# A change to a kernel

A Trainium2 kernel in Tile. Each change is traced through the code before it is run; then its result is given, and at the end why.

## The inputs

From the reference program:

~~~python
kernel_name = 'mk_gnn_preln_d1_gnn_r8_57709c'
_drawn_inputs = setup_inputs
def setup_inputs(seed: int=0):
    np.random.seed(seed)
    _w = jnp.asarray
    def _rec_inputs():
        import jax
        import jax.numpy as jnp
        _gk = jax.random.key(seed)
        x = -0.0003713 + 1 * jax.random.normal(jax.random.fold_in(_gk, 1), (12500, 128), jnp.float32)
        src = jax.random.randint(jax.random.fold_in(_gk, 2), (200000,), 0, 12500, jnp.int32)
        dst = jax.random.randint(jax.random.fold_in(_gk, 3), (200000,), 0, 12500, jnp.int32)
        _o = jnp.argsort(dst, stable=True)
        src = src[_o]
        dst = dst[_o]
        return (x, src, dst)
    x, src, dst = _rec_inputs()
    def _L0_gnn_setup():
        import jax, jax.numpy as jnp
        import numpy as np
        N, E, D, H = (12500, 75000, 128, 512)
        key = jax.random.key(seed)
        ks = jax.random.split(key, 9)
        s = 0.05
        return {'z': jax.random.normal(ks[0], (N, D), dtype=jnp.float32), 'edge_index': jax.random.randint(ks[1], (2, E), 0, N, dtype=jnp.int64), 'Wg': jax.random.normal(ks[2], (D, D), dtype=jnp.float32) * s, 'Ws': jax.random.normal(ks[3], (D, D), dtype=jnp.float32) * s, 'bg': jnp.zeros((D,), dtype=jnp.float32), 'W1': jax.random.normal(ks[4], (D, H), dtype=jnp.float32) * s, 'b1': jnp.zeros((H,), dtype=jnp.float32), 'W2': jax.random.normal(ks[5], (H, H), dtype=jnp.float32) * s, 'b2': jnp.zeros((H,), dtype=jnp.float32), 'W3': jax.random.normal(ks[6], (H, D), dtype=jnp.float32) * s, 'b3': jnp.zeros((D,), dtype=jnp.float32)}
    _L0_gnn_all = _L0_gnn_setup()
    _L0_gnn_in = {k: v for k, v in _L0_gnn_all.items() if k in ('Wg', 'Ws', 'bg', 'W1', 'b1', 'W2', 'b2', 'W3', 'b3')}
    del _L0_gnn_all
    return {'x': x, 'src': src, 'dst': dst, 'L0_gnn_Wg': _L0_gnn_in['Wg'], 'L0_gnn_Ws': _L0_gnn_in['Ws'], 'L0_gnn_bg': _L0_gnn_in['bg'], 'L0_gnn_W1': _L0_gnn_in['W1'], 'L0_gnn_b1': _L0_gnn_in['b1'], 'L0_gnn_W2': _L0_gnn_in['W2'], 'L0_gnn_b2': _L0_gnn_in['b2'], 'L0_gnn_W3': _L0_gnn_in['W3'], 'L0_gnn_b3': _L0_gnn_in['b3']}
def setup_inputs(seed=0):
    import zlib
    import numpy as np
    out = dict(_drawn_inputs(seed))
    spreads = {'L0_gnn_bg': (0.0, 0.1),
     'L0_gnn_b1': (0.0, 0.1),
     'L0_gnn_b2': (0.0, 0.1),
     'L0_gnn_b3': (0.0, 0.1)}
    factors = {}
    for name, (base, spread) in spreads.items():
        noise = np.random.default_rng([zlib.crc32(name.encode()), seed]).standard_normal(out[name].shape)
        drawn = base * np.exp(spread * noise) if base else spread * noise
        out[name] = jnp.asarray(drawn.astype(out[name].dtype))
    for name, factor in factors.items():
        out[name] = (out[name] * factor).astype(out[name].dtype)
    return out
~~~

## The kernel

This version passes the check below. Parts that the changes do not touch are left out, as marked.

~~~python
from contextlib import ExitStack
import concourse.bass as bass
import concourse.tile as tile
from concourse import mybir
from concourse._compat import with_exitstack
F32 = mybir.dt.float32
BF16 = mybir.dt.bfloat16
I32 = mybir.dt.int32
U8 = mybir.dt.uint8
AF = mybir.ActivationFunctionType
ALU = mybir.AluOpType
AX = mybir.AxisListType
PSUM = bass.MemoryType.PSUM
P = 128
EPS = 1e-5
CPR = 16
BLK = 512
PIECE = 10
GRP = 8
NRAW = 10
RAW0 = 256
STEP = 112
AHEAD = 24
LATE = 28
LEAD = 16
QUICK = 1312
SPREAD = 8
EVERY = 4
AT = 3
SHARES = 22, 90, 94
FROM, UNTIL = 104, 1540
SBUFS = 4
MARGIN = 18
TOGETHER = 4
LOADS = 32, 16, 16
TAB_AT = 17728
WINDOWS = ((0, 144), (1496, 88), (1536, 56), (1552, 40))
W_RAW = 160
W = 24
W_MAX = max(W_RAW, *(w for _, w in WINDOWS))
TILE_EVERY = 14
PAST = 255
MAY_BE_OFF = 240
SEEN = 656
TOLD = 14
EARLY = 3
NCOPY = 4
GPIECE = 16
GAHEAD = 3
def windowed(ctx, tc, x, src, dst, Wg, Ws, bg, W1, b1, W2, b2, W3, b3, out, flag):
    nc = tc.nc
    N, D = x.shape
    (E,) = src.shape
    H = W1.shape[1]
    HM = H // P
    NT = -(-N // P)
    NP = NT * P
    ROW = CPR * P
    NROW = -(-E // ROW)
    FULL = E // ROW
    REST = E - FULL * ROW
    NCH = -(-E // P)
    LAST = E - (NCH - 1) * P
    NCOL = NROW * CPR
# ... lines 65 to 68 left out
    def raw(c):
        return RAW0 <= c < RAW1 and (c - RAW0) % STEP < GRP
    def first(w, span=per):
        return (span - w) // 2
    def window(c):
        if raw(c):
            return per * (c - c % GRP) + first(W_RAW, per * GRP), W_RAW
        w = [w for c0, w in WINDOWS if c0 <= c][-1]
        return per * c + first(w), w
    each = E // N
    spans = [(first(W_RAW, per * GRP) - per * GRP, W_RAW + per * GRP), *((first(w) - per, w + per) for _, w in WINDOWS)]
    off = max(max(-f, f + w) for f, w in spans)
    ahead_of = P + MAY_BE_OFF
    past_end = P * (each + 1) + SEEN
    pad_dst = 2 * N // (PAST + 1) * (PAST + 1) + PAST
    assert each * N == E and pad_dst >= 2 * N - PAST and 0 < NT * P - N < P
    under, over = off + -(-ahead_of // each), off + -(-(SEEN - MAY_BE_OFF) // each)
    assert off + max(under, over) <= PAST
    assert all(under <= n <= N - over or n % (PAST + 1) != PAST for n in range(N))
    lanes = ([], [], [])
    slots = [c for c in range(AT, NCH, EVERY) if FROM <= c < UNTIL and not raw(c)]
    owed = [0.5 * n for n in SHARES] + [0.5 * (len(slots) - sum(SHARES))]
    for c in slots:
        owed = [o + n for o, n in zip(owed, [*SHARES, len(slots) - sum(SHARES)])]
        kind = max(range(4), key=lambda k: owed[k])
        owed[kind] -= len(slots)
        if kind < 3:
            lanes[kind].append(c)
    apart = sum(lanes, [])
    blocks, n = [], 0
    for w in [BLK] * (N // BLK - 1) + [BLK // 2] + [P] * 2 + [P - 16]:
        blocks.append((n, w))
        n += w
    blocks.append((n, N - n))
    assert 0 < N - n <= P
    dram = ctx.enter_context(tc.tile_pool(name="dram", bufs=1, space=bass.MemoryType.DRAM))
    const = ctx.enter_context(tc.tile_pool(name="const", bufs=1))
    raws = ctx.enter_context(tc.tile_pool(name="raws", bufs=1))
    rows_in = ctx.enter_context(tc.tile_pool(name="rows_in", bufs=AHEAD))
    rows_one = ctx.enter_context(tc.tile_pool(name="rows_one", bufs=SBUFS))
    ps_c = ctx.enter_context(tc.tile_pool(name="ps_c", bufs=1, space=PSUM))
    ps_a = ctx.enter_context(tc.tile_pool(name="ps_a", bufs=2, space=PSUM))
    ps_m = ctx.enter_context(tc.tile_pool(name="ps_m", bufs=3, space=PSUM))
    ps_b = ctx.enter_context(tc.tile_pool(name="ps_b", bufs=1, space=PSUM))
    ps_t = ctx.enter_context(tc.tile_pool(name="ps_t", bufs=1, space=PSUM))
    rsrc = const.tile([P, NRAW, GRP], I32, name="rsrc")
    rdst = const.tile([P, NRAW, GRP], I32, name="rdst")
# ... lines 116 to 119 left out
    setup = tc.tile_pool(name="setup", bufs=1)
    sp = setup.__enter__()
    jp = sp.tile([P, P], I32, name="jp")
    nc.gpsimd.iota(jp, pattern=[[1, P]], base=0, channel_multiplier=-1)
    lane_i = sp.tile([P, W_MAX], I32, name="lane_i")
    nc.gpsimd.iota(lane_i, pattern=[[1, W_MAX]], base=0, channel_multiplier=0)
    chunk_i = sp.tile([NROW, CPR], I32, name="chunk_i")
    nc.gpsimd.iota(chunk_i, pattern=[[1, CPR]], base=0, channel_multiplier=CPR)
    raw_i = sp.tile([P, NRAW], I32, name="raw_i")
    nc.gpsimd.iota(raw_i, pattern=[[per * STEP, NRAW]], base=window(RAW0)[0], channel_multiplier=0)
    raw_rows = []
    for g in range(NRAW):
        t = raws.tile([P, GRP, D], F32, name=f"raw{g}")
        for j in range(GRP):
# ... lines 134 to 136 left out
            )
        raw_rows.append(t)
    ident = const.tile([P, P], F32, name="ident")
    nc.vector.tensor_scalar(ident, jp, 0.0, None, op0=ALU.is_equal)
    eps = const.tile([P, 1], F32, name="eps")
    nc.vector.memset(eps, EPS)
    shared = ps_c.tile([P, BLK], F32, name="shared")
    lane = shared[:, :W_MAX]
    stats_raw = shared[:, BLK - 2 * NRAW * GRP :].rearrange("p (s c) -> p s c", s=2)
    assert W_MAX + 2 * NRAW * GRP <= BLK
    nc.vector.tensor_copy(lane, lane_i)
    def flat(t):
        return t.rearrange("p a b -> p (a b)")
    htab = dram.tile([NP, D], F32, name="htab")
    bytes_at = dram.tile([ahead_of + NROW * ROW + past_end], U8, name="bytes_at")
    tab = const.tile([P, NP], F32, name="tab")
    scol = const.tile([P, NCOL], I32, name="scol")
    ROWB = 4 * D
    places = [const.tile([NROW, CPR // EVERY, P], I32, name=f"place{i}") for i in range(2)]
    dloc = const.tile([P, NCOL], F32, name="dloc")
    OHS = 5
    oh_bufs = [const.tile([P, GRP, W], F32, name=f"oh{i}") for i in range(OHS)]
    near = const.tile([P, NRAW, GRP], F32, name="near")
    degs = const.tile([P, NT], F32, name="degs")
    found = const.tile([P, NT], F32, name="found")
    firsts = const.tile([NROW, CPR], F32, name="firsts")
    bases = const.tile([NROW, CPR], I32, name="bases")
    zeros = const.tile([P, P], BF16, name="zeros")
    nc.vector.memset(zeros, 0.0)
    begins = const.tile([1, NT], I32, name="begins")
    parity = const.tile([P, 2], F32, name="parity")
    for i in range(2):
        nc.vector.tensor_scalar(parity[:, i : i + 1], jp[:, :1], -1.0, float(i * P), op0=ALU.mult, op1=ALU.add)
    def spread(f, k):
        return f[:, :, None].to_broadcast([P, k, D])
    def centre(pool, xt, k, stats, bufs=2):
        nc.vector.tensor_reduce(stats[:, 0], xt, AX.X, ALU.add)
        nc.vector.scalar_tensor_tensor(xt, spread(stats[:, 0], k), -1.0 / D, xt, op0=ALU.mult, op1=ALU.add)
        sq = (pool.tile([P, PIECE, D], F32, name="sq") if bufs > 1 else pool.tile([P, GRP, W_RAW], F32, name="ohr", bufs=1)[:, :, :D])[:, :k]
        if bufs > 1:
            nc.scalar.activation(sq, xt, AF.Square)
        else:
            nc.vector.tensor_tensor(sq, xt, xt, op=ALU.mult)
        nc.vector.tensor_reduce(stats[:, 1], sq, AX.X, ALU.add)
    def factors(stats):
        nc.scalar.activation(stats[:, 1], stats[:, 1], AF.Sqrt, bias=eps, scale=1.0 / D)
        nc.vector.reciprocal(stats[:, 1], stats[:, 1])
    def scale(h, xt, k, stats):
        nc.vector.scalar_tensor_tensor(h, xt, 0.0, spread(stats[:, 1], k), op0=ALU.max, op1=ALU.mult)
    with tc.tile_pool(name="ln", bufs=2) as ln:
        def indices(name, a, pad, keep):
            r = sp.tile([NROW, ROW], I32, name="idx_raw")
# ... lines 189 to 201 left out
            else:
                r8 = sp.tile([NROW, ROW], U8, name="r8")
                nc.scalar.copy(r8, r.bitcast(U8).rearrange("r (e b) -> r e b", b=4)[:, :, 0])
                end = ahead_of + NROW * ROW
                nc.scalar.dma_start(bytes_at[ahead_of:end].rearrange("(r e) -> r e", e=ROW), r8)
                past = sp.tile([1, max(ahead_of, past_end)], U8, name="past")
# ... lines 208 to 210 left out
            rf = sp.tile([NROW, ROW], F32, name="idx_f")
            nc.vector.tensor_copy(rf, r)
            if name == "dst":
                by_chunk = rf.rearrange("r (q p) -> r q p", p=P)
                nc.vector.tensor_copy(firsts, by_chunk[:, :, 0])
                base = sp.tile([NROW, CPR], F32, name="base")
                nc.vector.tensor_tensor(base, firsts, lo, op=ALU.max)
                nc.vector.tensor_tensor(base, base, hi, op=ALU.min)
                nc.vector.tensor_copy(bases, base)
                nc.vector.tensor_tensor(
                    by_chunk, by_chunk, base[:, :, None].to_broadcast([NROW, CPR, P]), op=ALU.subtract
                )
            for q0 in range(0, CPR, 4):
                p = ps_m.tile([P, 4, P], F32, name="pm")
                for q in range(4):
                    nc.tensor.transpose(p[:, q, :NROW], rf[:, (q0 + q) * P : (q0 + q + 1) * P], ident[:NROW, :NROW])
                keep(q0, p[:, :, :NROW].rearrange("p q r -> p r q"))
        def by_row(t):
            return t.rearrange("p (r q) -> p r q", q=CPR)
        def keep_src(q0, p):
            nc.vector.tensor_copy(by_row(scol)[:, :, q0 : q0 + 4], p)
        def keep_dst(q0, p):
            nc.vector.tensor_copy(by_row(dloc)[:, :, q0 : q0 + 4], p)
        pieces = [(0, 4), (4, PIECE - 4)] + [(t, min(PIECE, NT - t)) for t in range(PIECE, NT, PIECE)]
        for i, (t0, k) in enumerate(pieces):
            xt = ln.tile([P, PIECE, D], F32, name="xt", bufs=3)
            whole = min(N - t0 * P, k * P) // P
            rest = min(N - t0 * P, k * P) - whole * P
            if rest:
                nc.vector.memset(xt[:, whole, :], 0.0)
            nc.sync.dma_start(xt[:, :whole, :], x[t0 * P : (t0 + whole) * P, :].rearrange("(t p) d -> p t d", p=P))
            if rest:
                nc.sync.dma_start(xt[:rest, whole, :], x[(t0 + whole) * P : N, :])
            if i == 1:
                indices("src", src, 0, keep_src)
            stats = ps_a.tile([P, BLK], F32, name="agg")[:, : 2 * k].rearrange("p (s t) -> p s t", s=2)
            xt = xt[:, :k]
            centre(ln, xt, k, stats)
            factors(stats)
            h = ln.tile([P, PIECE, D], F32, name="h", bufs=2)
            scale(h[:, :k], xt, k, stats)
            nc.sync.dma_start(htab[t0 * P : (t0 + k) * P, :].rearrange("(t p) d -> p t d", p=P), h[:, :k])
        number = sp.tile([NROW, CPR], F32, name="number")
        nc.vector.tensor_copy(number, chunk_i)
        lo, hi, more = (sp.tile([NROW, CPR], F32, name=n) for n in ("lo", "hi", "more"))
        w0 = WINDOWS[0][1]
        for t, off in ((lo, first(w0)), (hi, first(w0) + w0 - W)):
            nc.vector.tensor_scalar(t, number, float(per), float(off), op0=ALU.mult, op1=ALU.add)
        for (_, w0), (c0, w) in zip(WINDOWS, WINDOWS[1:]):
            for t, off in ((lo, first(w) - first(w0)), (hi, first(w) + w - first(w0) - w0)):
                nc.vector.tensor_scalar(more, number, float(c0), float(off), op0=ALU.is_ge, op1=ALU.mult)
                nc.vector.tensor_tensor(t, t, more, op=ALU.add)
        nc.vector.tensor_scalar(lo, lo, 0.0, None, op0=ALU.max)
        nc.vector.tensor_scalar(hi, hi, float(N - W), None, op0=ALU.min)
        indices("dst", dst, pad_dst, keep_dst)
        steps = dloc[:, RAW0:RAW1].rearrange("p (u k) -> p u k", k=STEP)
# ... lines 267 to 271 left out
    wg = const.tile([P, D], F32, name="wg")
    nc.scalar.dma_start(wg, Wg)
    ws = const.tile([P, D], F32, name="ws")
    nc.scalar.dma_start(ws, Ws)
    w1 = const.tile([P, H], F32, name="w1")
    nc.scalar.dma_start(w1, W1)
    w2 = const.tile([P, HM, H], F32, name="w2")
    nc.scalar.dma_start(w2, W2.rearrange("(k p) f -> p k f", p=P))
    w3 = const.tile([P, HM, D], F32, name="w3")
    nc.scalar.dma_start(w3, W3.rearrange("(k p) f -> p k f", p=P))
    bgc = const.tile([P, 1], F32, name="bgc")
    nc.scalar.dma_start(bgc, bg.rearrange("(p o) -> p o", o=1))
    b1c = const.tile([P, HM], F32, name="b1c")
    b2c = const.tile([P, HM], F32, name="b2c")
# ... lines 286 to 288 left out
    b3c = const.tile([P, 1], F32, name="b3c")
    nc.scalar.dma_start(b3c, b3.rearrange("(p o) -> p o", o=1))
    hbytes = htab.rearrange("n d -> (n d)").bitcast(U8)
    first_only = const.tile([P, 2], F32, name="first_only")
    nc.vector.memset(first_only[:, :1], 1.0)
    nc.vector.memset(first_only[:, 1:], 0.0)
    minus = const.tile([P, P], F32, name="minus")
    nc.vector.tensor_scalar(minus, ident, -1.0, None, op0=ALU.mult)
    ident_ones = const.tile([P, 1], F32, name="ident_ones")
    nc.vector.memset(ident_ones, 1.0)
    ed = ctx.enter_context(tc.tile_pool(name="ed", bufs=3))
    ml = ctx.enter_context(tc.tile_pool(name="ml", bufs=2))
    rows_t, ohs, acc = {}, {}, {}
    class pe:
        def matmul(*a, **k):
            tc.keep_in_program_order(nc.tensor.matmul(*a, **k))
        def transpose(*a, **k):
            tc.keep_in_program_order(nc.tensor.transpose(*a, **k))
    def sp_dma(*a):
        tc.keep_in_program_order(nc.sync.dma_start(*a))
    def gather(c):
        r = rows_in.tile([P, D], F32, name="rows")
        nc.gpsimd.indirect_dma_start(
            out=r, out_offset=None, in_=htab,
            in_offset=bass.IndirectOffsetOnAxis(ap=scol[:, c : c + 1], axis=0),
        )
        rows_t[c] = r
    def offsets(lane, c, p0):
        step, first_at = (4, TAB_AT) if lane else (ROWB, 0)
        r, q = divmod(c, CPR)
        kind = (mybir.EngineType.SP, mybir.EngineType.Activation, mybir.EngineType.DVE)[lane]
        loads, vs = nc.values_load_multi_w_load_instructions(
            places[min(lane, 1)][r : r + 1, q // EVERY, p0 : p0 + LOADS[lane]], engines=[kind], min_val=first_at,
            max_val=first_at + (N - 1) * step,
            skip_runtime_bounds_check_because="src holds rows of x, as the indirect DMAs take it to",
        )
        for ld in loads:
            if lane == 2 and last:
                tc.add_manual_dep(
# ... lines 328 to 330 left out
            tc.keep_in_program_order(ld)
        if lane:
            vs = [v.with_bounds(min_val=first_at, max_val=first_at + (N - 1) * step, guaranteed_mod_val=0, out_of_modulus=4) for v in vs]
        return enumerate(vs, p0)
    def row_loads(lane):
        for c in lanes[lane]:
            r = rows_one.tile([P, D], F32, name="srows")
            rows_t[c] = r
            rb = r.bitcast(U8)
            for p0 in range(0, P, LOADS[0]):
                for p, v in offsets(lane, c, p0):
                    sp_dma(rb[p : p + 1, :], hbytes[bass.ds(v, ROWB)].rearrange("(o b) -> o b", o=1))
                    if (p + 1) % TOGETHER == 0:
                        yield
    columns, last = {}, []
    def two(lane, c, p0):
        by_pair = columns[c].rearrange("p (t i) -> p i t", t=2)
        at_v = dict(offsets(lane, c, p0))
        for p in range(p0, p0 + LOADS[lane], 2):
            a, b = (tab[:, bass.ds((at_v[q] - TAB_AT) // 4, 1)] for q in (p, p + 1))
            yield p, by_pair[:, p // 2], a, b
    def column_copies():
        for c in lanes[1]:
            columns[c] = ed.tile([P, P], F32, name="cols1", bufs=3)
            for p0 in range(0, P, LOADS[1]):
                for p, to, *ab in two(1, c, p0):
                    for t, of in enumerate(ab):
                        tc.keep_in_program_order(nc.scalar.copy(to[:, t : t + 1], of))
                    if (p + 2) % TOGETHER == 0:
                        yield
    def column_pairs():
        for c in lanes[2]:
            columns[c] = ed.tile([P, P], F32, name="cols2", bufs=4)
            for p0 in range(0, P, LOADS[2]):
                for p, to, a, b in two(2, c, p0):
                    last[:] = [tc.keep_in_program_order(nc.vector.scalar_tensor_tensor(
                        to, first_only, a, b.to_broadcast([P, 2]), op0=ALU.mult, op1=ALU.add
                    ))]
                yield
    def turn(c):
        pt, both = ps_m.tile([P, 4, P], F32, name="pm"), columns.pop(c)
        if c in lanes[1]:
            pe.transpose(pt[:, 0, :], both, ident)
        else:
            pe.matmul(pt[:, 0, :], both, ident, start=True, stop=False, skip_group_check=True)
            pe.matmul(pt[: P // 2, 0, :], both[:, P // 2 :], minus, start=False, stop=True, skip_group_check=True)
        r = ed.tile([P, D], F32, name="turned", bufs=4)
        act.copy(r, pt[:, 0, :])
        rows_t[c] = r
    class act:
        def activation(*a, **k):
            tc.keep_in_program_order(nc.scalar.activation(*a, **k))
        def copy(*a):
            tc.keep_in_program_order(nc.scalar.copy(*a))
    def raw_stats(i):
        return stats_raw[:, :, i * GRP : (i + 1) * GRP]
    def raw_scaled(i):
        h = raw_rows[i]
        scale(h, h, GRP, raw_stats(i))
        for j in range(GRP):
            rows_t[RAW0 + i * STEP + j] = h[:, j]
    nearby, newest = {}, []
    def onehot(g):
        k = min(GRP, NCH - g * GRP)
        is_raw = raw(g * GRP)
        w = W_RAW if is_raw else W
        oh = ed.tile([P, GRP, W_RAW], F32, name="ohr", bufs=1) if is_raw else oh_bufs[g % OHS]
        newest[:] = [nc.vector.tensor_tensor(
            oh[:, :k, :w], lane[:, None, :w].to_broadcast([P, k, w]),
            dloc[:, g * GRP : g * GRP + k][:, :, None].to_broadcast([P, k, w]), op=ALU.is_equal,
        )]
        ohs[g] = oh
    def told_begins():
        less = flat(ed.tile([P, GRP, W_RAW], F32, name="ohr", bufs=1)).bitcast(U8)
        less = less[:NROW, : NT * CPR].rearrange("r (t q) -> r t q", q=CPR)
        nc.vector.scalar_tensor_tensor(
            less, firsts[:, None, :].to_broadcast([NROW, NT, CPR]), 1.0 / P,
            lane[:NROW, :NT, None].to_broadcast([NROW, NT, CPR]), op0=ALU.mult, op1=ALU.is_lt,
        )
        many = degs[:NROW, :]
        nc.vector.tensor_reduce(many, less, AX.X, ALU.add)
        p = flat(ps_m.tile([P, 4, P], F32, name="pm"))
        pe.matmul(p[:1, :NT], ident_ones[:NROW], many, start=True, stop=True)
        nc.vector.tensor_scalar(begins, p[:1, :NT], float(P), float(ahead_of - P - MAY_BE_OFF), op0=ALU.mult, op1=ALU.add)
    told = {}
    def seen(t):
        if t % TOLD == 0:
            u = min(t + TOLD, NT)
            loads, vs = nc.values_load_multi_w_load_instructions(
                begins[:1, t:u], engines=[mybir.EngineType.SP], min_val=0, max_val=NCH * P,
                skip_runtime_bounds_check_because="a count of chunks is at most the number of chunks",
            )
            for ld in loads:
                tc.keep_in_program_order(ld)
            told.update(enumerate(vs, t))
        w = ed.tile([P, SEEN], U8, name="nearby", bufs=4)
        at_v = bytes_at[bass.ds(told.pop(t), (P - 1) * each + SEEN)]
        sp_dma(w, bass.AP(tensor=at_v.tensor, offset=at_v.offset, ap=[[each, P], [1, SEEN]]))
        nearby[t] = w
    def tallied(t):
# ... lines 431 to 434 left out
        if newest:
            tc.add_manual_dep(
# ... lines 437 to 443 left out
    def checked():
# ... lines 445 to 448 left out
        ext = const.tile([P, 2, k], F32, name="ext")
# ... lines 450 to 457 left out
        worst = const.tile([P, 2], F32, name="worst")
# ... lines 459 to 461 left out
    def outside(worst):
        k = N - (NT - 1) * P
        nc.vector.tensor_reduce(worst[:, 1:], found[:, : NT - 1], AX.X, ALU.add)
        nc.vector.tensor_tensor(worst[:k, 1:], worst[:k, 1:], found[:k, NT - 1 :], op=ALU.add)
        p = flat(ps_m.tile([P, 4, P], F32, name="pm"))
        pe.matmul(p[:1, :2], ident_ones, worst, start=True, stop=True)
        missed = const.tile([1, 1], F32, name="missed")
        nc.vector.tensor_scalar(missed, p[:1, 1:2], float(E), None, op0=ALU.not_equal)
        nc.vector.tensor_tensor(flag, p[:1, :1], missed, op=ALU.max)
# ... lines 471 to 477 left out
    def count(b):
        n, m = blocks[b]
        t0, t1 = n // P, -(-(n + m) // P)
        dg = flat(ps_m.tile([P, 4, P], F32, name="pm"))
        for t in range(t0, t1):
            pe.transpose(dg[:, (t - t0) * P : (t - t0 + 1) * P], degs[:, t : t + 1].to_broadcast([P, P]), ident)
        rd = ml.tile([P, BLK], F32, name="rd", bufs=2)
        nc.vector.tensor_copy(rd[:, :m], dg[:, n - t0 * P : n - t0 * P + m])
        rds[b] = rd
    across = [[c for c in reach[b] if c in reach[b + 1]] for b in range(len(blocks) - 1)] + [[]]
    inside = [[c for c in cs if c not in across[b] and (b == 0 or c not in across[b - 1])] for b, cs in enumerate(reach)]
    assert all(sum(c in cs for cs in across + inside) == 1 for c in range(NCH))
    edge = {}
    def edge_span(b):
        spans = [window(c) for c in across[b]]
        return min(lo for lo, _ in spans), max(lo + w for lo, w in spans)
    places_of = {}
    def place(c, a0, a1):
        if raw(c):
            lo, w = window(c)
            return slice(max(lo, a0), min(lo + w, a1)), slice(max(lo, a0) - lo, min(lo + w, a1) - lo)
        if c not in places_of:
            r, q = divmod(c, CPR)
# ... lines 501 to 505 left out
            for ld in loads:
                tc.keep_in_program_order(ld)
            places_of.update(enumerate(vs, c))
        lo, w = window(c)
        most = min(lo + w, a1) - W
        at_v = places_of.pop(c).with_bounds(min_val=min(max(lo, a0), most), max_val=most)
        return bass.ds(at_v, W), slice(0, W)
    def moved(s, by):
        if isinstance(s, slice):
            return slice(s.start - by, s.stop - by)
        return bass.ds(s.start - by, W)
    def cleared(pool, name, w):
        t = pool.tile([P, BLK], F32, name=name)
        pe.matmul(
            t[:, :w], zeros, zeros[:, :1].to_broadcast([P, w]), start=True, stop=False, skip_group_check=True
        )
        return t
    def add(c):
        rows, oh = rows_t.pop(c), ohs[c // GRP][:, c % GRP]
        b = min(b for b, cs in enumerate(reach) if c in cs)
        n, m = blocks[b]
        if c in across[b]:
# ... lines 528 to 530 left out
            to, of = place(c, e0, e1)
            pe.matmul(
                edge[b][:, moved(to, e0)], rows, oh[:, of], start=False, stop=(c == across[b][-1]), skip_group_check=True
            )
            if c == across[b][-1]:
                sums = ed.tile([P, 288], F32, name="sums", bufs=4)
                act.copy(sums[:, : e1 - e0], edge.pop(b)[:, : e1 - e0])
                edges[b] = sums
            return
        if b not in acc:
            acc[b] = cleared(ps_a, "agg", m)
        to, of = place(c, n, n + m)
        pe.matmul(
            acc[b][:, moved(to, n)], rows, oh[:, of], start=False, stop=(c == inside[b][-1]), skip_group_check=True
        )
    edges = {}
    def merged(b, mT):
        n, m = blocks[b]
        rd = rds.pop(b)
        parts = []
        if inside[b]:
            spans = [window(c) for c in inside[b]]
            parts.append((max(min(lo for lo, _ in spans), n), min(max(lo + w for lo, w in spans), n + m), acc[b], n))
        for e in (b - 1, b):
            if e >= 0 and across[e]:
                e0, e1 = edge_span(e)
                parts.append((max(e0, n), min(e1, n + m), edges[e], e0))
        cuts = sorted({a for a0, a1, _, _ in parts for a in (a0, a1)})
        for a0, a1 in zip(cuts, cuts[1:]):
            over = [t[:, a0 - o : a1 - o] for p0, p1, t, o in parts if p0 <= a0 and a1 <= p1]
            out = mT[:, a0 - n : a1 - n]
            s = over[0]
            for t in over[1:]:
                nc.vector.tensor_tensor(out, s, t, op=ALU.add)
                s = out
            nc.vector.tensor_tensor(out, s, rd[:, a0 - n : a1 - n], op=ALU.mult)
    owns, xss, stores = {}, {}, []
    def own(s):
        n0 = s * BLK
        k = -(-min(BLK, N - n0) // P)
        hb = ml.tile([P, BLK // P, D], F32, name="xb")
        sp_dma(hb[:, :k], htab[n0 : n0 + k * P, :].rearrange("(t p) d -> p t d", p=P))
        owns[s] = hb
    def own_turned(s):
        k = -(-min(BLK, N - s * BLK) // P)
        hb = owns.pop(s)
        pt = ps_t.tile([P, BLK // P, P], F32, name="pt")
        for t in range(k):
            pe.transpose(pt[:, t, :], hb[:, t, :], ident)
        act.copy(tab[:, s * BLK : s * BLK + k * P], pt[:, :k, :].rearrange("p t n -> p (t n)"))
    def own_part(b):
        n0, n = blocks[b]
        whole = n // P
        if n == BLK:
            xb = ml.tile([P, BLK // P, D], F32, name="xb")
        else:
            xb = ml.tile([P, -(-n // P), D], F32, name=f"xs{b}", bufs=1)
        if whole:
            sp_dma(xb[:, :whole, :], x[n0 : n0 + whole * P, :].rearrange("(t p) d -> p t d", p=P))
        if n > whole * P:
            sp_dma(xb[: n - whole * P, whole, :], x[n0 + whole * P : n0 + n, :])
        xss[b] = xb
    mTs, h0s, h1s, h2s, h3s = {}, {}, {}, {}, {}
    def costs(b):
        n = blocks[b][1]
        return n, 4 * (n / 2400 + 0.003), 0.5 + n / 1200
    def wide(b):
        return (P, 2) if blocks[b][1] <= P else (BLK, 1)
    def mean(b):
        n, mm, hop = costs(b)
        yield 0, 0
        size, bufs = wide(b)
        mTs[b] = ml.tile([P, size], F32, name=f"mT_{size}", bufs=bufs)
        merged(b, mTs[b])
    def part0(b):
        n, mm, hop = costs(b)
        n0 = blocks[b][0]
        yield mm, 0
        p0 = flat(ps_m.tile([P, 4, P], F32, name="pm"))
        pe.matmul(p0[:, :n], ws, tab[:, n0 : n0 + n], start=True, stop=False)
        yield mm, n / 90
        pe.matmul(p0[:, :n], wg, mTs.pop(b)[:, :n], start=False, stop=True)
        size, bufs = wide(b)
        h0s[b] = ml.tile([P, size], F32, name=f"h0_{size}", bufs=bufs)
        act.activation(h0s[b][:, :n], p0[:, :n], AF.Relu, bias=bgc)
    def part1(b, spread):
        n, mm, hop = costs(b)
        size, bufs = wide(b)
        h0, h1s[b] = h0s.pop(b), ml.tile([P, HM, size], F32, name=f"h1_{size}", bufs=bufs)
        for m in range(HM):
            if spread and m > 1:
                yield 0, 0
            yield mm, hop if m == 0 else 0
            p1 = flat(ps_m.tile([P, 4, P], F32, name="pm"))
            pe.matmul(p1[:, :n], w1[:, m * P : (m + 1) * P], h0[:, :n], start=True, stop=True)
            act.activation(h1s[b][:, m, :n], p1[:, :n], AF.Tanh, bias=b1c[:, m : m + 1])
    def part2(b):
        n, mm, hop = costs(b)
        size, bufs = wide(b)
        if n == BLK:
            own_part(b)
        h1, h2s[b] = h1s.pop(b), ml.tile([P, HM, size], F32, name=f"h2_{size}", bufs=bufs)
        for m in range(HM):
            p2 = flat(ps_m.tile([P, 4, P], F32, name="pm"))
            for kk in range(HM):
                yield mm, hop if m == 0 and kk == HM - 1 else 0
                pe.matmul(
                    p2[:, :n], w2[:, kk, m * P : (m + 1) * P], h1[:, kk, :n], start=(kk == 0), stop=(kk == HM - 1)
                )
            act.activation(h2s[b][:, m, :n], p2[:, :n], AF.Tanh, bias=b2c[:, m : m + 1])
    def part3(b):
        n, mm, hop = costs(b)
        h2 = h2s.pop(b)
        p3 = flat(ps_m.tile([P, 4, P], F32, name="pm"))
        for kk in range(HM):
            yield mm, hop if kk == HM - 1 else 0
            pe.matmul(p3[:, :n], w3[:, kk, :], h2[:, kk, :n], start=(kk == 0), stop=(kk == HM - 1))
        size, bufs = wide(b)
        h3s[b] = ml.tile([P, size], F32, name=f"h3_{size}", bufs=bufs)
        act.activation(h3s[b][:, :n], p3[:, :n], AF.Identity, bias=b3c)
    def part4(b):
        n0, (n, mm, hop) = blocks[b][0], costs(b)
        k, whole = -(-n // P), n // P
        rest = n - whole * P
        xb, h3 = xss.pop(b), h3s.pop(b)
        yield k * 0.225, hop
        po = ps_t.tile([P, BLK // P, P], F32, name="pt")
        for t in range(k):
            r = min(P, n - t * P)
            pe.transpose(po[:r, t, :], h3[:, t * P : t * P + r], ident)
        o = ml.tile([P, BLK // P, D], F32, name="o")
        if whole:
            nc.vector.tensor_tensor(o[:, :whole], po[:, :whole], xb[:, :whole], op=ALU.add)
            stores.append((at, out[n0 : n0 + whole * P, :].rearrange("(t p) d -> p t d", p=P), o[:, :whole, :]))
        if rest:
            nc.vector.tensor_tensor(o[:rest, whole], po[:rest, whole], xb[:rest, whole], op=ALU.add)
            stores.append((at, out[n0 + whole * P : n0 + n, :], o[:rest, whole, :]))
    def one_by_one(*parts):
        for part in parts:
            yield from part()
    def layers(b, prev, older):
        part = lambda f, *a: lambda: f(*a)
        of = lambda block, *parts: [] if block is None else [part(f, block) for f in parts]
        if reach[b][-1] + LEAD < QUICK:
            return one_by_one(
                part(mean, b), *of(older, part3), part(part0, b), *of(prev, part2), *of(older, part4),
                part(part1, b, True),
            )
        return one_by_one(
            *of(older, part3), *of(prev, part2), *of(older, part4), *of(prev, part3, part4),
            part(mean, b), part(part0, b), part(part1, b, False), *of(b, part2, part3, part4),
        )
    order = [c for c in range(NCH) if not raw(c) and c not in apart]
    def load_times(lane):
        use = [sum(o < c for o in order) for c in lanes[lane]]
        if not use:
            return
        step = (use[-1] - use[0]) // max(1, len(use) - 1)
        use = [max(FROM - 46 + MARGIN, use[0] - step), *use] if lane else [use[0] - step * k for k in range(SBUFS - 1, 0, -1)] + use
        if lane == 0:
            use = [max(u, FROM // 2 + 7 * step // 8 * i) for i, u in enumerate(use)]
        some = LOADS[2] if lane == 2 else TOGETHER
        for i in range(len(lanes[lane])):
            for k in range(P // some):
                yield max(1, use[i] + (use[i + 1] - use[i]) * k * some // P - (0, MARGIN, MARGIN + GRP)[lane])
    loading = [
        (loads, list(load_times(i))) for i, loads in enumerate((row_loads(0), column_copies(), column_pairs()))
    ]
    turns = sorted((max(1, sum(o < c for o in order) - MARGIN // 2), c) for c in sum(lanes[1:], []))
    work, done, nxt, behind = [], 0, 0, 0
    ngrp = -(-NCH // GRP)
    now = at = 0
    def store(upto):
        while stores and stores[0][0] <= upto:
            sp_dma(*stores.pop(0)[1:])
    def soonest():
        two = work[: 2 if len(work) > 1 and work[1][3] < work[0][3] and work[0][4] else 1]
        return min(two, key=lambda w: max(w[2], now), default=None)
    def go_on(w):
        nonlocal now
        if w:
            now = max(now, w[2]) + w[1]
            w[1:4] = *next(w[0], (None, 0)), w[3] + 1
            w[2] += now
            if w[1] is None:
                work.remove(w)
    nown = -(-N // BLK)
    own(0)
    own(1)
    own_turned(0)
    own(2)
    onehot(0)
    onehot(1)
    told_begins()
    for t in range(EARLY):
        seen(t)
    counted = 0
    for c in range(NCH):
        g = c // GRP
        at = c
        store(c if c >= QUICK else c - LATE)
        if c % GRP == 0 and g + 2 < ngrp:
            onehot(g + 2)
# ... lines 734 to 741 left out
        if c % (GRP // 2) == 0 and g + 2 < ngrp:
            copies, times = loading[2]
            while times and times[0] <= behind:
                times.pop(0)
                next(copies, 0)
        while c % GRP == GRP // 2 and counted < len(blocks) and reach[counted][-1] // GRP <= g + (c >= QUICK):
            count(counted)
            counted += 1
        while nxt < len(order) and nxt < behind + AHEAD:
            gather(order[nxt])
            nxt += 1
        if not raw(c) and c not in apart:
            behind += 1
            for rows_of_lane, times in loading[:2]:
                while times and times[0] <= behind:
                    times.pop(0)
                    next(rows_of_lane, 0)
            while turns and turns[0][0] <= behind:
                turn(turns.pop(0)[1])
        if c >= QUICK:
            there = 7.5 + 1.251 * (NRAW * GRP + order.index(c)) if c not in apart else 0
            if c == QUICK:
                now = there - SPREAD
            while soonest() and max(now, soonest()[2]) < there:
                go_on(soonest())
            now = max(now, there) + 0.27
        add(c)
        lead = LEAD if c < QUICK else 2
        if done < len(blocks) and (c - lead if across[done] else c) >= reach[done][-1]:
            quick = reach[done][-1] + LEAD >= QUICK
            prev, older = (i if i >= 0 and reach[i][-1] + LEAD < QUICK else None for i in (done - 1, done - 2))
            older = None if quick and prev is None else older
            work.append([layers(done, prev, older), 0, 0, 0, quick and blocks[done][1] <= P])
            done += 1
        if c % TILE_EVERY == 1 and c // TILE_EVERY < NT:
            tallied(c // TILE_EVERY)
            if c // TILE_EVERY == NT - 1:
                outside(worst)
            if c // TILE_EVERY + EARLY < NT:
                seen(c // TILE_EVERY + EARLY)
        if c % 2 == 1 and c // 2 + 1 < nown:
            own_turned(c // 2 + 1)
            if c // 2 + 3 < nown:
                own(c // 2 + 3)
        if c < QUICK:
            if c % 2 == 0:
                go_on(work[0] if work else None)
        if c == QUICK:
            for b, (_, n) in enumerate(blocks):
                if n < BLK:
                    own_part(b)
    while soonest():
        go_on(soonest())
        store(NCH)
def general(ctx, tc, x, src, dst, Wg, Ws, bg, W1, b1, W2, b2, W3, b3, out):
    nc = tc.nc
    N, D = x.shape
    (E,) = src.shape
    H = W1.shape[1]
    HM = H // P
    assert D == P and H % P == 0
    NT = -(-N // P)
    NP = NT * P
    TAIL = N - (NT - 1) * P
    NR = NP + P
    ROW = CPR * P
    NROW = -(-E // ROW)
    FULL = E // ROW
    REST = E - FULL * ROW
    NGROUP = -(-E // (NCOPY * P))
    assert NROW <= P and NT <= P and TAIL < P and REST
    dram = ctx.enter_context(tc.tile_pool(name="g_dram", bufs=1, space=bass.MemoryType.DRAM))
    const = ctx.enter_context(tc.tile_pool(name="g_const", bufs=1))
    keep = ctx.enter_context(tc.tile_pool(name="g_keep", bufs=1))
    htab = dram.tile([NP, D], F32, name="htab")
    agg = [dram.tile([NR, D], F32, name=f"agg{j}") for j in range(NCOPY)]
    jp = const.tile([P, P], I32, name="jp")
    nc.gpsimd.iota(jp, pattern=[[1, P]], base=0, channel_multiplier=-1)
    ident = const.tile([P, P], F32, name="ident")
    nc.vector.tensor_scalar(ident, jp, 0.0, None, op0=ALU.is_equal)
    before = const.tile([P, P], F32, name="before")
    nc.vector.tensor_scalar(before, jp, 0.0, None, op0=ALU.is_lt)
    lane_i = const.tile([P, P], I32, name="lane_i")
    nc.gpsimd.iota(lane_i, pattern=[[1, P]], base=0, channel_multiplier=0)
    lane = const.tile([P, P], BF16, name="lane")
    nc.vector.tensor_copy(lane, lane_i)
    spare_i = const.tile([P, 1], I32, name="spare_i")
    nc.gpsimd.iota(spare_i, pattern=[[1, 1]], base=NP, channel_multiplier=1)
    spare = const.tile([P, 1], F32, name="spare")
    nc.vector.tensor_copy(spare, spare_i)
    eps = const.tile([P, 1], F32, name="eps")
    nc.vector.memset(eps, EPS)
    pieces = [(t, min(GPIECE, NT - t)) for t in range(0, NT, GPIECE)]
    xs = []
    for i, (t0, nt) in enumerate(pieces):
        xt = keep.tile([P, nt, D], F32, name=f"x{i}")
        rows = min(N - t0 * P, nt * P)
        whole = rows // P
        if rows < nt * P:
            nc.vector.memset(xt[:, whole, :], 0.0)
        nc.sync.dma_start(xt[:, :whole, :], x[t0 * P : (t0 + whole) * P, :].rearrange("(t p) d -> p t d", p=P))
        if rows < nt * P:
            nc.sync.dma_start(xt[:TAIL, whole, :], x[(t0 + whole) * P : N, :])
        xs.append(xt)
    cols_pool = tc.tile_pool(name="g_cols", bufs=1)
    cols = cols_pool.__enter__()
    setup = tc.tile_pool(name="g_setup", bufs=1)
    sp = setup.__enter__()
    raw = {}
    for name, a, pad in (("src", src, 0), ("dst", dst, N)):
        r = sp.tile([NROW, ROW], I32, name=f"{name}_raw")
# ... lines 853 to 859 left out
    wg = const.tile([P, D], F32, name="wg")
    nc.scalar.dma_start(wg, Wg)
    ws = const.tile([P, D], F32, name="ws")
    nc.scalar.dma_start(ws, Ws)
    w1 = const.tile([P, H], F32, name="w1")
    nc.scalar.dma_start(w1, W1)
    w2 = const.tile([P, HM, H], F32, name="w2")
    nc.scalar.dma_start(w2, W2.rearrange("(k p) f -> p k f", p=P))
    w3 = const.tile([P, HM, D], F32, name="w3")
    nc.scalar.dma_start(w3, W3.rearrange("(k p) f -> p k f", p=P))
    bgc = const.tile([P, 1], F32, name="bgc")
    nc.scalar.dma_start(bgc, bg.rearrange("(p o) -> p o", o=1))
    b1c = const.tile([P, HM], F32, name="b1c")
    b2c = const.tile([P, HM], F32, name="b2c")
# ... lines 874 to 876 left out
    b3r = const.tile([P, D], F32, name="b3r")
    nc.scalar.dma_start(b3r, bass.AP(tensor=b3.tensor, offset=b3.offset, ap=[[0, P], [1, D]]))
    ZC = NR * D // P // 9
    zero = sp.tile([P, ZC], F32, name="zero")
# ... lines 881 to 886 left out
    NCOL = NROW * CPR
    dcol = cols.tile([P, NROW, CPR], F32, name="dcol")
    scol = cols.tile([P, NROW, CPR], I32, name="scol")
    ps_tr = tc.tile_pool(name="g_ps_tr", bufs=2, space=PSUM)
    pst = ps_tr.__enter__()
    for name, col in (("src", scol), ("dst", dcol)):
        rf = sp.tile([NROW, ROW], F32, name=f"{name}_f", tag="rf")
        nc.vector.tensor_copy(rf, raw[name])
        for q0 in range(0, CPR, 4):
            p = pst.tile([P, 4, P], F32, name="tr")
# ... lines 897 to 901 left out
    to_spare = cols.tile([P, NCOL], F32, name="to_spare")
    nc.vector.tensor_scalar(to_spare, dcol, -1.0, spare, op0=ALU.mult, op1=ALU.add)
    dint = sp.tile([P, NCOL], I32, name="dint")
    nc.vector.tensor_copy(dint, dcol)
    part = sp.tile([P, NCOL], I32, name="part")
    nc.vector.tensor_scalar(part, dint, P - 1, None, op0=ALU.bitwise_and)
    dlow = cols.tile([P, NCOL], BF16, name="dlow")
    nc.vector.tensor_copy(dlow, part)
    part2 = sp.tile([P, NCOL], I32, name="part2", tag="part")
    nc.vector.tensor_scalar(part2, dint, 7, None, op0=ALU.logical_shift_right)
    dhigh = cols.tile([P, NCOL], BF16, name="dhigh")
    nc.vector.tensor_copy(dhigh, part2)
    hT = []
    with tc.tile_pool(name="g_ln", bufs=2) as ln:
        for i, (t0, nt) in enumerate(pieces):
            st = ln.tile([P, GPIECE, 6], F32, name="st")
            mv = ln.tile([P, GPIECE, 2], F32, name="mv")
# ... lines 919 to 921 left out
            rstd = ln.tile([P, GPIECE], F32, name="rstd")
            shift = ln.tile([P, GPIECE], F32, name="shift")
# ... lines 924 to 928 left out
            h = ln.tile([P, GPIECE, D], F32, name="h")
# ... lines 930 to 934 left out
            ht = keep.tile([P, nt * P], F32, name=f"hT{i}")
            for a in range(0, nt, 4):
                k = min(4, nt - a)
                p = pst.tile([P, 4, P], F32, name="tr")
# ... lines 939 to 947 left out
    rdeg = keep.tile([P, NT], F32, name="rdeg")
    G = NCOPY
    with (
        tc.tile_pool(name="g_ed", bufs=2) as ed,
        tc.tile_pool(name="g_ed_in", bufs=GAHEAD + 1) as ed_in,
        tc.tile_pool(name="g_ps_b", bufs=2, space=PSUM) as ps_b,
        tc.tile_pool(name="g_ps_s", bufs=2, space=PSUM) as ps_s,
        tc.tile_pool(name="g_ps_d", bufs=1, space=PSUM) as ps_d,
    ):
        deg = ps_d.tile([P, NT], F32, name="deg")
        def gather(g):
            rows = ed_in.tile([P, G, D], F32, name="rows")
            for j in range(G):
                c = g * G + j
                nc.gpsimd.indirect_dma_start(
                    out=rows[:, j, :], out_offset=None, in_=htab,
                    in_offset=bass.IndirectOffsetOnAxis(ap=scol[:, c : c + 1], axis=0),
                )
            return rows
        def add(g, rows):
            cs = slice(g * G, (g + 1) * G)
            across = ps_b.tile([P, G, P], F32, name="across")
# ... lines 970 to 972 left out
            same = ed.tile([P, G, P], F32, name="same")
# ... lines 974 to 976 left out
            dup = ed.tile([P, G, P], F32, name="dup")
            nc.vector.tensor_tensor(dup, same, before[:, None, :].to_broadcast([P, G, P]), op=ALU.mult)
            cnt = ed.tile([P, G], F32, name="cnt")
            nc.vector.tensor_reduce(cnt, dup, AX.X, ALU.add)
            off = ed.tile([P, G], F32, name="off")
            nc.vector.scalar_tensor_tensor(off, cnt, 0.0, to_spare[:, cs], op0=ALU.is_gt, op1=ALU.mult)
            idx = ed.tile([P, G], I32, name="idx", bufs=4)
            nc.vector.tensor_tensor(idx, off, dcol[:, cs], op=ALU.add)
            sums = ps_s.tile([P, G, D], F32, name="sums")
            for j in range(G):
                nc.tensor.matmul(sums[:, j, :], same[:, j, :], rows[:, j, :], start=True, stop=True)
            sums_sb = ed.tile([P, G, D], F32, name="sums_sb", bufs=4)
# ... lines 989 to 994 left out
            low = ed.tile([P, G, P], BF16, name="low")
# ... lines 996 to 999 left out
            high = ed.tile([P, G, NT], BF16, name="high")
# ... lines 1001 to 1017 left out
    with (
        tc.tile_pool(name="g_ml_in", bufs=3) as ml_in,
        tc.tile_pool(name="g_ml", bufs=2) as ml,
        tc.tile_pool(name="g_ps_t", bufs=2, space=PSUM) as ps_t,
        tc.tile_pool(name="g_ps_m", bufs=4, space=PSUM) as ps_m,
        tc.tile_pool(name="g_ps_o", bufs=2, space=PSUM) as ps_o,
    ):
        for t0 in range(0, NT, 4):
# ... lines 1026 to 1028 left out
            parts = ml_in.tile([P, NCOPY, 4, D], F32, name="parts")
# ... lines 1030 to 1034 left out
            mean = ml.tile([P, 4, D], F32, name="mean")
            nc.vector.tensor_tensor(mean[:, :k], parts[:, 0, :k], parts[:, 1, :k], op=ALU.add)
            other = ml.tile([P, 4, D], F32, name="other")
# ... lines 1038 to 1042 left out
            pt = ps_t.tile([P, 4, P], F32, name="pt")
            for t in range(k):
                nc.tensor.transpose(pt[:, t, :], mean[:, t, :], ident)
            mT = ml.tile([P, 4 * P], F32, name="mT")
            nc.vector.tensor_copy(mT[:, :n], pt[:, :k, :].rearrange("p t n -> p (t n)"))
            p0 = ps_m.tile([P, 4 * P], F32, name="pm")
            nc.tensor.matmul(p0[:, :n], ws, hT[i][:, a * P : a * P + n], start=True, stop=False)
            nc.tensor.matmul(p0[:, :n], wg, mT[:, :n], start=False, stop=True)
            h0 = ml.tile([P, 4 * P], F32, name="h0")
            nc.scalar.activation(h0[:, :n], p0[:, :n], AF.Relu, bias=bgc)
            h1 = ml.tile([P, HM, 4 * P], F32, name="h1")
            for m in range(HM):
                p1 = ps_m.tile([P, 4 * P], F32, name="pm")
                nc.tensor.matmul(p1[:, :n], w1[:, m * P : (m + 1) * P], h0[:, :n], start=True, stop=True)
                nc.scalar.activation(h1[:, m, :n], p1[:, :n], AF.Tanh, bias=b1c[:, m : m + 1])
            h2 = ml.tile([P, HM, 4 * P], F32, name="h2")
            for m in range(HM):
                p2 = ps_m.tile([P, 4 * P], F32, name="pm")
# ... lines 1061 to 1066 left out
            po = ps_o.tile([P, 4, D], F32, name="po")
# ... lines 1068 to 1073 left out
            o = ml.tile([P, 4, D], F32, name="o")
# ... lines 1075 to 1082 left out
def gnn_kernel(ctx: ExitStack, tc: tile.TileContext, *args):
    nc = tc.nc
    keep = ctx.enter_context(tc.tile_pool(name="flags", bufs=1))
    flag = keep.tile([1, 1], I32, name="flag")
    with ExitStack() as inner:
        windowed(inner, tc, *args, flag)
    outside = nc.values_load(flag, min_val=0, max_val=P)
    with tc.If(outside > 0):
        with ExitStack() as inner:
            general(inner, tc, *args)
_INS = [
# ... lines 1094 to 1096 left out
_OUTS = [((12500, 128), "float32")]
def kernel(**inputs):
# ... lines 1099 to 1105 left out
    for name in _INS:
        a = _np.ascontiguousarray(inputs[name])
        arrays[f"in_{name}_dram"] = a
        args.append(nc.dram_tensor(f"in_{name}_dram", a.shape, _mybir.dt.from_np(a.dtype), kind="ExternalInput").ap())
    for i, (shape, dtype) in enumerate(_OUTS):
        dt = _mybir.dt.from_np(_np.dtype(dtype))
        args.append(nc.dram_tensor(f"out_{i}_dram", shape, dt, kind="ExternalOutput").ap())
# ... lines 1113 to 1118 left out
~~~

## The check

Each version is built for the chip and then run in the instruction-level simulator with its race detector on. The run must end, and the outputs must be finite and agree with the reference within bounds. A version can fail by a data race, a semaphore race, a deadlock, NaN or inf, wrong values, a read of memory that it has not written, or a refusal by the build. The simulator fills memory that was never written with NaN and refuses most reads of bytes that still belong to an earlier tile. Tile gives a tile its slot at its first write; tiles of one tag take their slots in the order in which the code first writes them, while other ready work may be reordered; a deadlock over slots is found when the kernel is built.

## Change 1, to the kernel above

~~~diff
--- before.py
+++ after.py
@@ -27,8 +27,8 @@
 SPREAD = 8
 EVERY = 4
 AT = 3
-SHARES = 22, 90, 94
-FROM, UNTIL = 104, 1540
+SHARES = 24, 104, 102
+FROM, UNTIL = 24, 1540
 SBUFS = 4
 MARGIN = 18
 TOGETHER = 4
@@ -232,6 +232,16 @@
         def keep_dst(q0, p):
             nc.vector.tensor_copy(by_row(dloc)[:, :, q0 : q0 + 4], p)
         pieces = [(0, 4), (4, PIECE - 4)] + [(t, min(PIECE, NT - t)) for t in range(PIECE, NT, PIECE)]
+        def turned(h, t0, k):
+            for s in range(0, k, 4):
+                m = min(4, k - s)
+                pt = ps_t.tile([P, BLK // P, P], F32, name="pt")
+                for t in range(m):
+                    nc.tensor.transpose(pt[:, t, :], h[:, s + t, :], ident)
+                nc.scalar.copy(
+                    tab[:, (t0 + s) * P : (t0 + s + m) * P], pt[:, :m, :].rearrange("p t n -> p (t n)")
+                )
+        unturned = []
         for i, (t0, k) in enumerate(pieces):
             xt = ln.tile([P, PIECE, D], F32, name="xt", bufs=3)
             whole = min(N - t0 * P, k * P) // P
@@ -247,9 +257,13 @@
             xt = xt[:, :k]
             centre(ln, xt, k, stats)
             factors(stats)
+            while unturned:
+                turned(*unturned.pop())
             h = ln.tile([P, PIECE, D], F32, name="h", bufs=2)
             scale(h[:, :k], xt, k, stats)
             nc.sync.dma_start(htab[t0 * P : (t0 + k) * P, :].rearrange("(t p) d -> p t d", p=P), h[:, :k])
+            unturned.append((h, t0, k))
+        turned(*unturned.pop())
         number = sp.tile([NROW, CPR], F32, name="number")
         nc.vector.tensor_copy(number, chunk_i)
         lo, hi, more = (sp.tile([NROW, CPR], F32, name=n) for n in ("lo", "hi", "more"))
@@ -564,20 +578,7 @@
                 nc.vector.tensor_tensor(out, s, t, op=ALU.add)
                 s = out
             nc.vector.tensor_tensor(out, s, rd[:, a0 - n : a1 - n], op=ALU.mult)
-    owns, xss, stores = {}, {}, []
-    def own(s):
-        n0 = s * BLK
-        k = -(-min(BLK, N - n0) // P)
-        hb = ml.tile([P, BLK // P, D], F32, name="xb")
-        sp_dma(hb[:, :k], htab[n0 : n0 + k * P, :].rearrange("(t p) d -> p t d", p=P))
-        owns[s] = hb
-    def own_turned(s):
-        k = -(-min(BLK, N - s * BLK) // P)
-        hb = owns.pop(s)
-        pt = ps_t.tile([P, BLK // P, P], F32, name="pt")
-        for t in range(k):
-            pe.transpose(pt[:, t, :], hb[:, t, :], ident)
-        act.copy(tab[:, s * BLK : s * BLK + k * P], pt[:, :k, :].rearrange("p t n -> p (t n)"))
+    xss, stores = {}, []
     def own_part(b):
         n0, n = blocks[b]
         whole = n // P
@@ -686,7 +687,7 @@
         if not use:
             return
         step = (use[-1] - use[0]) // max(1, len(use) - 1)
-        use = [max(FROM - 46 + MARGIN, use[0] - step), *use] if lane else [use[0] - step * k for k in range(SBUFS - 1, 0, -1)] + use
+        use = [use[0] - step, *use] if lane else [use[0] - step * k for k in range(SBUFS - 1, 0, -1)] + use
         if lane == 0:
             use = [max(u, FROM // 2 + 7 * step // 8 * i) for i, u in enumerate(use)]
         some = LOADS[2] if lane == 2 else TOGETHER
@@ -714,11 +715,6 @@
             w[2] += now
             if w[1] is None:
                 work.remove(w)
-    nown = -(-N // BLK)
-    own(0)
-    own(1)
-    own_turned(0)
-    own(2)
     onehot(0)
     onehot(1)
     told_begins()
@@ -779,10 +775,6 @@
                 outside(worst)
             if c // TILE_EVERY + EARLY < NT:
                 seen(c // TILE_EVERY + EARLY)
-        if c % 2 == 1 and c // 2 + 1 < nown:
-            own_turned(c // 2 + 1)
-            if c // 2 + 3 < nown:
-                own(c // 2 + 3)
         if c < QUICK:
             if c % 2 == 0:
                 go_on(work[0] if work else None)
~~~

### Trace

1. The diff, hunk by hunk.
   - `SHARES` becomes 24, 104, 102 and `FROM` becomes 24. These set which chunks go to `lanes`, and the load timing.
   - A new `turned(h, t0, k)` transposes `h` into the `ps_t` tag "pt" (1 bank) and copies it into `tab`.
   - `unturned` defers that work by one piece, and one call follows the loop.
   - `own`, `own_turned` and `owns` are removed. They reloaded `htab` through tag "xb" and filled `tab`.
   - In `load_times`, lanes 1 and 2 lose the `max(FROM - 46 + MARGIN, ...)` clamp.
   - The `own(...)` calls before and inside the main loop go.

2. Does `turned` cover all of `tab`? NT = 98, so the pieces are (0,4), (4,6), (10,10) ... (80,10), (90,8). For k=6, s=0 gives m=4 and s=4 gives m=2. For k=10, m is 4, 4, 2; for k=8, 4 and 4. Columns run from 0 to 98*128 = 12544 = NP without a hole. Tile 97 has 84 rows of x, and its rest is memset before the load, so its h is finite. Covered.

3. Does `h` live long enough? `h` has bufs=2. Piece i's h is read by `turned` in trip i+1, before that trip's h is first written, so two slots suffice. The last one is read inside the `ln` block. The pop empties a one-entry list each trip. No cycle forms.

4. PSUM: the pools hold 1+2+3+1+1 = 8 banks, unchanged. "pt" is [P,4,P] F32 = 2048 bytes, one bank. The transposes are fp32 in and out with `ident` written earlier, and ScalarE copies PSUM to SBUF, which is allowed. Both transposes and copy are tracked tile accesses, so their waits are generated. `part4` shares the tag with the same shape and comes later.

5. Removed blocks: the waits that went with them were `htab` store to reload, and reload to transpose. Readers of `tab` are now `two` and `part0`, both after the new writers in program order. The gathers still read `htab` by themselves. Tag "xb" remains in `own_part`. Nothing is left that reads `owns`.

6. Which chunks go to the lanes? Slots are c = 27, 31, ..., 1539, which is 379. The ten raw groups start at multiples of 8 and each hold two c with c%4 = 3, so 359 remain, assuming the unseen `RAW1` spans the NRAW groups. The fourth share is 359-230 = 129. `owed` starts at [12, 52, 51, 64.5].
   - 27: [36,156,153,193.5], kind 3, to -165.5.
   - 31: [60,260,255,-36.5], kind 1, to -99.
   - 35: [84,5,357,92.5], kind 2, to -2.
   - 39: [108,109,100,221.5], kind 3, to -137.5.
   - 43: [132,213,202,-8.5], kind 1, to -146.
   - 47: [156,-42,304,120.5], kind 2, to -55.
   - 51: [180,62,47,249.5], kind 3, to -109.5.
   - 55: [204,166,149,19.5], kind 0.

   So `lanes[0][0]` is 55.

7. Lanes 1 and 2 with the clamp gone: are columns complete before `turn`? Lane 1's first chunk is 31, with 31 order chunks before it, and `turn` at 31-9 = 22. Its step is about 11, so its 32 times run from max(1, 20-18) = 2 to about 12. Lane 2's first chunk is 35, with 34 before it, and `turn` at 25. Its times end near 34-26 = 8, polled every four chunks. Both finish first. Later chunks keep the same margins of 18 and 26 against 9. Slots: chunk i+1 begins MARGIN before chunk i's use, so about two are alive, within 3 and 4.

8. Lane 0 needs the same test. Chunk 55 has 55 chunks before it, less apart 31, 35, 43 and 47, so use[0] = 51. `lanes[0]` has 24 entries, since the final owed is 12+24*359-359n. By the even spacing (359/24, about 15 slots) the last lies near slot 352, c near 1511, with about 1511-80-225 = 1206 order chunks before it. Then step = (1206-51)//23 = 50. An error of several slots at the end moves it by at most one.

9. The extended list begins 51-150, 51-100, 51-50, 51. The line `max(u, FROM // 2 + 7 * step // 8 * i)` gives entry 0 = max(-99, 12) = 12, and entry 1 = max(-49, 12+43) = 55. Chunk 55's loads therefore have times 12 + 43*k//32 for k = 0..31: k=0 at 12, k=16 at 33, k=29 at 50, k=30 at 52, k=31 at 53.

10. Are k=30 and k=31 issued before `add(55)`? The trip of c=54 raises `behind` to 51 and pops times up to 51. Chunk 55 is in `apart`, so its own trip skips the block `if not raw(c) and c not in apart`. `add(55)` then runs with `behind` = 51. Each `next` ends at the `yield` after four partitions, so k=0..29 wrote partitions 0 to 119. Partitions 120 to 127 are written only in later trips, at `behind` 52 and 53.

11. Does anything fill them? `r` comes from `rows_one`, bufs=4, and this is its first tile. `rows_t[c] = r` is set at generator start, so `rows_t.pop(55)` succeeds without a KeyError. Part of `add` is left out, but both printed matmuls take `rows` whole, with K = 128. No memset touches "srows". The dependency tracker makes the late DMAs wait for the matmul (write after read); it cannot move them ahead.

12. How sensitive is this to step? All 32 times are at most 51 only if 7*step//8 <= 41, hence step <= 47. That would need a last use at or below 51+47*23+22 = 1154, some 50 below the estimate. Steps of 49 and 48 give D = 42 and k=31 at 52, still late. So the finding stands without the exact value.

13. Was this avoided before? With FROM = 104 the first lane-0 chunk was past 107, use[0] above 100, while entry 1 was about 52+46 = 98. The floor did not pass the use. The next new chunk is safe: loads 55 to about 96, with use near 101.

14. Weighing: `tab`, h slots, PSUM and lanes 1 and 2 close. The lane-0 floor pushes the last two groups of chunk 55's row loads behind the matmul that reads them, on every schedule. The forecast is a read of eight never-written partitions of the first "srows" tile; NaN would only be its consequence.

Verdict before the run: it reads memory that it has not written, or goes out of bounds (chance of passing: 4 in 100).

### Result

The version read memory that it had not written, or went out of bounds.

~~~text
RuntimeError: Attempt to read data for sbuf tensor srows_1817 (id: 142) accessed memory that's partially uninitialized
~~~

## Trying a fix

Steps 9 to 11 found this fault. The message's `srows_1817` (id 142) is a tile of tag "srows"; its partially uninitialized bytes fit partitions 120 to 127 of chunk 55's tile, whose loads at 52 and 53 follow `add(55)` at `behind` 51.

~~~diff
--- before.py
+++ after.py
@@ -690,5 +690,5 @@
         use = [use[0] - step, *use] if lane else [use[0] - step * k for k in range(SBUFS - 1, 0, -1)] + use
         if lane == 0:
-            use = [max(u, FROM // 2 + 7 * step // 8 * i) for i, u in enumerate(use)]
+            use = [max(u, 7 * step // 8 * i) for i, u in enumerate(use)]
         some = LOADS[2] if lane == 2 else TOGETHER
         for i in range(len(lanes[lane])):
~~~

Without `FROM // 2`, chunk 55 loads between `behind` 1 and 41, before its use at 51. The next lane-0 chunks, 123 and 179, are used at 108 and 155, with windows 43 to 86 and 86 to 129. The fifth tile starts near 172, so four slots suffice. `SHARES`, `FROM` and the early `tab` stay. The remaining risk is a second fault hidden behind this one, likely in the early column copies or a slot wait; their printed margins look sound. Chance of passing: 86 in 100.

The patched version passed the check.

The run confirms that the earlier loads close the read; it was not run on a chip. The patch cures the fault: by estimate chunk 55's last load time is 41, ten counts before its use. `SHARES`, `FROM` and the early `tab` stay. It gives up the `FROM // 2` delay, so floor-bound lane-0 loads begin up to 12 counts sooner (chunk 55's begin at 1 instead of 12). The second windows and slot margins rest on the same estimated step.

## Why change 1 failed

The code's load schedule decides the case: `FROM` sets both where `lanes` begins and the floor of the lane-0 load times, and a chunk in `apart` does not raise `behind` in its own trip. Before the change, FROM = 104 protected these lines. By recount the first lane-0 chunk was 135 with use 131, against a floor near 97.

A chip would be harmed (not run): by the printed code the matmul multiplies eight partitions that hold leftover bytes, and the row loads come later in program order.

The trace in hindsight. The forecast was right. Step 10 decided it, on steps 6, 8 and 9; the owed values, 51, 50, 43 and the times 52 and 53 recount correctly. Step 12's limit (step at most 47, last use at most 1154) also holds.

Step 13's "about 52+46 = 98" comes to 97 on a closer estimate. With first use 131 and last near 1230 over 22 entries, step is 52, 7*52//8 is 45, and entry 1 is 97. Its "use near 101" for the next chunk is an even-spacing estimate; continuing `owed` gives chunk 123 with use 108. Both conclusions stand. Step 7 is also inexact for lane 2: its chunk i+1 begins `MARGIN + GRP` = 26 before chunk i's use, not `MARGIN`, so up to about three of its tiles are alive rather than two, still within its 4 slots.

Step 6 assumed the unseen `RAW1`, and step 8 estimated the last slot by even spacing. Steps 10 and 11 rested on a partly printed `add`. The first result settles that an "srows" tile is read incomplete and, since the run began, that the build found no deadlock over slots, the `h` slots included; it does not test the values in `tab` or of lanes 1 and 2. The patched version keeps all of these, and the same choice of chunks, and passed the check, which bears out steps 2 to 7 on those points.

To carry over. When a constant that selects which chunks use a staged load path is moved earlier, recompute the last load time of each chunk it affects, the first above all and floors included, against the count at which its consumer is written. An item that does not advance the counter needs every load due by the preceding count.
